# Gated scan, spectral dynamic filter and feed-forward block over images

A Trainium2 kernel in raw Bass, and a series of changes to it. Each change is traced through the code, then its result is given.

The program runs in stages that hand data on through DRAM scratch tensors: group-norm statistics, a gated scan layer, a forward spectrum, a dynamic filter, an inverse spectrum and a feed-forward part. Each stage gives every engine that it uses its own instruction stream, and in most stages a `schedule` function fixes the order in which most streams take their steps, so that one batch loads while another computes. In `inverse_spectrum` the sync engine loads `f_re` and `f_im`, TensorE multiplies along height into `ps_re` and `ps_im` and along width into `ps_x`, and ScalarE and VectorE move the results out of PSUM. Most SBUF buffers there exist twice and alternate by batch as slot `s`. Counting semaphores order all of it: a credit added at the start stands for buffers that are free at first, and each wait names the count at which the producer or the last reader is done.

## The inputs

The reference program's inputs, by name, type and shape:

~~~text
x: float32 [8, 64, 256, 256]
L0_conv_gn_w: float32 [64]
L0_conv_gn_b: float32 [64]
L0_conv_gate_w: float32 [64, 64]
L0_conv_gate_b: float32 [64]
L0_conv_upd_w: float32 [64, 64]
L0_conv_upd_b: float32 [64]
L1_conv_norm1_w: float32 [64]
L1_conv_norm1_b: float32 [64]
L1_conv_fgn1_w: float32 [64, 2, 3, 3]
L1_conv_fgn1_b: float32 [64]
L1_conv_fgn2_w: float32 [1152, 64, 1, 1]
L1_conv_fgn2_b: float32 [1152]
L1_conv_norm2_w: float32 [64]
L1_conv_norm2_b: float32 [64]
L1_conv_ffn1_w: float32 [128, 64, 1, 1]
L1_conv_ffn1_b: float32 [128]
L1_conv_ffn2_w: float32 [64, 128, 1, 1]
L1_conv_ffn2_b: float32 [64]
~~~

## The kernel

This version passes the check below. Parts that the changes do not touch are left out, as marked.

~~~python
import numpy as np
import concourse.bass as bass
from concourse import mybir
from contextlib import ExitStack
FP32 = mybir.dt.float32
BF16 = mybir.dt.bfloat16
I32 = mybir.dt.int32
ALU = mybir.AluOpType
ACT = mybir.ActivationFunctionType
AX = mybir.AxisListType
C = 64
S = 256
HW = S * S
P = 128
KW = S // 2 + 1
GROUPS = 8
TAPS = 9
PW = KW + 2
TILE = 170
TILES = 10
CHUNK = TILE * TILES
CHUNKS = -(-S * PW // CHUNK)
FLAT_OUT = CHUNK * CHUNKS
HALO = 2 * PW + 2
FLAT_IN = FLAT_OUT + HALO
ROWS = 8
SPAN = ROWS * S
BLK = 512
BLKS = SPAN // BLK
NCH = S // ROWS
LNJ = SPAN // P
PACK = 2 * LNJ
PI = float(np.pi)
PI_BELOW = 3.1415925
class Memory:
    def __init__(self, nc, stack):
        self.nc, self.stack = nc, stack
    def sb(self, name, shape, dt=FP32):
        return self.stack.enter_context(self.nc.sbuf_tensor(name, shape, dt))
    def ps(self, name, shape):
        return self.stack.enter_context(self.nc.psum_tensor(name, shape, FP32))
    def sem(self, name):
        return self.stack.enter_context(self.nc.semaphore(name))
    def sems(self, name, n=2):
        return [self.sem(f"{name}_{i}") for i in range(n)]
# ... lines 46 to 75 left out
            def _(sp):
                sp.dma_start(group_avg[:, :], cst["group_avg"]).then_inc(consts, 16)
                for half in range(2):
                    rows = slice(half * C, half * C + C)
                    sp.dma_start(wb[rows, 0:1], cst["gn_w"]).then_inc(consts, 16)
                    sp.dma_start(wb[rows, 1:2], cst["gn_b"]).then_inc(consts, 16)
                with sp.Fori(0, n_pairs) as a:
                    with sp.Fori(0, HW // span // 2) as i:
                        for s in range(2):
                            sp.wait_ge(counted[s], a * (HW // span // 2) + (i + 1))
                            sp.dma_start(x_in[s][:, :], view[a, i * 2 + s, :, :]).then_inc(loaded[s], 16)
                sp.wait_ge(result_ready, 2)
                sp.dma_start(d_scale, scale[:, :]).then_inc(stored, 16)
                sp.dma_start(d_shift, shift[:, :]).then_inc(stored, 16)
                sp.wait_ge(stored, 32)
# ... lines 91 to 126 left out
            def _(pe):
                pe.wait_ge(consts, 5 * 16)
                pe.wait_ge(dev_ready, 1)
                pe.matmul(ps_mean[:, :], group_avg[:, :], dev[:, :], start=True, stop=True).then_inc(mean_ready, 1)
                pe.wait_ge(dev_ready, 2)
                pe.matmul(ps_var[:, :], group_avg[:, :], var_c[:, :], start=True, stop=True).then_inc(var_ready, 1)
            @block.scalar
            def _(act):
                act.wait_ge(std_ready, 1)
                act.wait_ge(var_ready, 1)
                act.activation(std[:, :], ps_var[:, :], ACT.Sqrt, bias=eps[:, 0:1]).then_inc(std_ready, 1)
# ... lines 138 to 153 left out
def gated_scan_layer(nc, x_pairs, n_pairs, cst, d_scale, d_shift, d_y, d_xn):
    with ExitStack() as stack:
# ... lines 156 to 200 left out
        def schedule(eng, start_pair, front, middle, back, tail, lag=2):
            with eng.Fori(0, n_pairs) as a:
                def run(stage, i, position):
                    n = i * 2 + position
                    stage(a, n, position % 2, a * NCH + n, a * half + i + position // 2)
                def step(i, s, complete):
                    run(front, i, s)
                    run(middle, i, s - 1)
                    if complete:
                        run(back, i, s - lag)
                    run(tail, i, s - 1)
                start_pair(a)
                run(front, 0, 0)
                step(0, 1, False)
                for i in range(1, lag - 1):
                    for s in range(2):
                        step(i, s, i * 2 + s >= lag)
                with eng.Fori(lag - 1, half) as i:
                    for s in range(2):
                        step(i, s, True)
                run(middle, half, -1)
                run(back, half, -lag)
                run(tail, half, -1)
                for chunk in range(1 - lag, 0):
                    run(back, half, chunk)
        def nothing(*_):
            pass
        cols = lambda t, b: t[:, b * BLK:(b + 1) * BLK]
# ... lines 229 to 237 left out
        with nc.Block() as block:
            @block.sync
            def _(sp):
                load_layer_norm_constants(sp, cst, center, var_pack, spread32, consts)
                sp.dma_start(scale[:, :], d_scale).then_inc(consts, 16)
                sp.dma_start(shift[:, :], d_shift).then_inc(consts, 16)
                sp.wait_ge(zeroed, 1)
                for h in range(2):
                    r = slice(h * C, h * C + C)
                    sp.dma_start(w_raw[r, 0, r], cst["gate_wT"]).then_inc(consts, 16)
                    sp.dma_start(w_raw[r, 1, r], cst["upd_wT"]).then_inc(consts, 16)
                    sp.dma_start(b_raw[r, :], cst["gate_upd_b"]).then_inc(consts, 16)
                    sp.dma_start(ln_wb[r, 0:1], cst["norm1_w"]).then_inc(consts, 16)
                    sp.dma_start(ln_wb[r, 1:2], cst["norm1_b"]).then_inc(consts, 16)
                def front(a, n, s, k, ks):
                    sp.wait_ge(y_done, k + 1)
                    sp.dma_start(x_in[s][:, :], x_v[a, n, :, :]).then_inc(x_loaded[s], 16)
                schedule(sp, nothing, front, nothing, nothing, nothing)
                for s in range(2):
                    sp.wait_ge(y_stored[s], 16 * n_pairs * half + 16)
                    sp.wait_ge(xn_stored[s], 16 * n_pairs * half + 16)
# ... lines 259 to 344 left out
            def _(pool):
                pool.sem_inc(fed, 2)
                pool.sem_inc(y_done, 2)
                for s in range(2):
                    pool.sem_inc(y_stored[s], 16)
                def front(a, n, s, k, ks):
                    pool.wait_ge(scanned, k + 2)
                    pool.wait_ge(down_done, k + 2)
                    pool.tensor_tensor(by_row(feed), rows(keep[s][:, :]), rows(across[:, :]), ALU.mult).then_inc(fed, 1)
                    pool.wait_ge(down_done, k + 3)
                    pool.wait_ge(y_stored[s], ks * 16 + 16)
                    pool.wait_ge(center_mm, k * BLKS + 1)
                    pool.tensor_tensor(rows(y[s][:, :]), rows(x_in[s][:, :]), by_row(down[s]), ALU.add).then_inc(y_done, 1)
                schedule(pool, nothing, front, nothing, nothing, nothing)
            @block.vector
            def _(dve):
# ... lines 361 to 373 left out
                def start_pair(a):
# ... lines 375 to 387 left out
                    dve.wait_ge(bias_mm, a + 1)
                    dve.tensor_tensor(bias[:, :], b_raw[:, :], ps_gate[0][:, 0:2], ALU.add).then_inc(fold_step, 1)
                    dve.wait_ge(fold_step, a * 3 + 4)
                    dve.tensor_scalar(neg_bias[:, :], bias[:, 0:1], -1.0, None, ALU.mult).then_inc(bias_ready, 1)
                def front(a, n, s, k, ks):
                    for b in range(BLKS):
# ... lines 394 to 397 left out
                        dve.scalar_tensor_tensor(cols(drive, b), ps_upd[b % 2][:, :], bias[:, 1:2], cols(keep[s], b),
                                                 ALU.add, ALU.mult).then_inc(driven, 1)
                    dve.wait_ge(driven, k * BLKS + (BLKS + 2))
                    dve.wait_ge(fed, k + 2)
# ... lines 402 to 405 left out
                def height_scan(a, n, s, k, ks):
# ... lines 407 to 411 left out
                    dve.tensor_tensor_scan(flat(down[s]), flat(gate[s]), flat(feed), 0.0, ALU.mult,
                                           ALU.add).then_inc(down_done, 1)
                def middle(a, n, s, k, ks):
                    dve.wait_ge(std_done, k + 2)
# ... lines 416 to 471 left out
BATCH = 8
LOAD = 4
SIGN = -2 ** 31
def forward_spectrum(nc, d_xn, n_images, cst, d_mp):
    n_batches = n_images * C // BATCH
    with ExitStack() as stack:
# ... lines 478 to 510 left out
        def inner(tile_):
            return tile_[:, :, :, :].rearrange("p c t f -> p (c t) f")[:, :, 1:1 + KW]
        def schedule(eng, batch):
            batch(0, 0, None)
            with eng.Fori(0, n_batches // 2 - 1) as i:
                batch(i * 2 + 1, 1, (i * 2, 0, i))
                batch(i * 2 + 2, 0, (i * 2 + 1, 1, i))
            i = n_batches // 2 - 1
            batch(i * 2 + 1, 1, (i * 2, 0, i))
        last = (n_batches - 1, 1, n_batches // 2 - 1)
        with nc.Block() as block:
            @block.sync
            def _(sp):
                sp.dma_start(forward[:, :, :, :], cst["forward"]).then_inc(consts, 16)
                sp.wait_ge(zeroed, 1)
                with sp.Fori(0, n_border) as j:
                    sp.dma_start(border_v[j, :, 0:PW], zeros[0:C, 0:PW]).then_inc(border, 16)
                    sp.dma_start(border_v[j, :, (S + 1) * PW:FLAT_IN], zeros[0:C, :]).then_inc(border, 16)
                with sp.Fori(0, n_batches) as b:
                    for g in range(2):
                        sp.wait_ge(col_mm, b * BATCH + (g + 1) * LOAD)
                        for t in range(2):
                            sp.dma_start(x_in[g][:, t, :, :], x_v[b, g, t, :, :, :]).then_inc(x_loaded[g], 16)
                sp.wait_ge(border, 32 * n_border)
            @block.tensor
            def _(pe):
# ... lines 537 to 539 left out
                def along_height(b, c):
                    k = b * BATCH + c
                    if c % LOAD == 0:
                        pe.wait_ge(x_loaded[c // LOAD], b * 32 + 32)
                    pe.wait_ge(col_copied, k + 1)
                    pe.wait_ge(col_mirrored, k + 1)
                    for wt in range(2):
                        for t in range(2):
                            ins = pe.matmul(ps_col[c % 2][:, wt, 0:2 * KW],
                                            x_in[c // LOAD][:, t, c % LOAD, wt * P:wt * P + P],
                                            forward[:, t, 0, :], start=(t == 0), stop=(t == 1))
                    ins.then_inc(col_mm, 1)
# ... lines 552 to 572 left out
            def _(act):
# ... lines 574 to 578 left out
                def copy_columns(k, c):
                    act.wait_ge(col_mm, k + (BATCH + 1))
                    act.wait_ge(spec_mm, k + 1)
                    act.activation(by_col[c % 2][:, :, :], ps_col[c % 2][:, :, 0:2 * KW], ACT.Copy).then_inc(col_copied, 1)
                def copy_spectrum(k, c, s, n):
                    act.wait_ge(spec_mm, k + 3)
                    if c == 0:
                        act.wait_ge(phase_done, n)
                    act.activation(spec[s][:, c, :, :], ps_spec[c % 2][:, :, 0:2 * KW], ACT.Identity,
                                   bias=tiny[:, 1:2]).then_inc(spec_copied, 1)
                def polar(step, n, s, ns):
                    re, im = re_im(s)
                    if step == 0:
                        act.wait_ge(spec_copied, n * BATCH + (BATCH + 2))
                        act.wait_ge(phase_done, n + 1)
                        act.activation(work_a[:, :, :], re, ACT.Square)
                        act.activation(work_b[:, :, :], im, ACT.Square).then_inc(squared, 1)
                    elif step == 1:
                        act.wait_ge(summed, n + 1)
                        act.activation(work_b[:, :, :], work_a[:, :, :], ACT.Sqrt).then_inc(rooted, 1)
                    elif step == 3:
                        act.preload_act_table_set("natural_log_exp_and_others")
                        act.wait_ge(divisor, n + 1)
                        act.activation(work_a[:, :, :], work_a[:, :, :], ACT.Ln).then_inc(log_taken, 1)
                        act.wait_ge(log_taken, n + 1)
                        act.activation(work_a[:, :, :], work_a[:, :, :], ACT.Exp, scale=-1.0).then_inc(inverted, 1)
                    elif step == 4:
                        act.wait_ge(rooted, n + 1)
                        act.wait_ge(stored[s], ns * 64 + 16)
                        act.activation(inner(mag[s]), work_b[:, :, :], ACT.Identity, bias=tiny[:, 0:1]).then_inc(mag_done, 1)
                    elif step == 5:
                        act.wait_ge(ratio, n + 1)
                        act.wait_ge(mag_done, n + 1)
                        act.activation(work_b[:, :, :], work_a[:, :, :], ACT.Arctan).then_inc(angle, 1)
                    elif step == 7:
                        act.wait_ge(mag_done, n + 1)
                        act.wait_ge(phase_done, n + 2)
                        for g, plane in enumerate((mag[s], phase[s])):
                            for t in range(2):
                                act.dma_start(rows_v[g, n, t, :, :, :], plane[:, :, t, :]).then_inc(stored[s], 16)
                def batch(n, s, former):
                    for c in range(BATCH):
                        copy_columns(n * BATCH + c, c)
                        if c or former:
                            copy_spectrum(n * BATCH + (c - 1), (c - 1) % BATCH, s if c else 1 - s, n)
# ... lines 624 to 629 left out
                for s in range(2):
                    act.wait_ge(stored[s], n_batches // 2 * 64 + 16)
            @block.gpsimd
            def _(pool):
                for s in range(2):
                    pool.memset(mag[s][:, :, :, :], 0.0)
                    pool.memset(phase[s][:, :, :, :], 0.0)
                pool.memset(zeros[:, :], 0.0).then_inc(zeroed, 1)
                pool.memset(tiny[:, 1:2], 0.0)
                pool.memset(tiny[:, 0:1], 1e-8).then_inc(zeroed, 1)
                def polar(n, s):
                    pool.wait_ge(squared, n + 1)
                    pool.tensor_tensor(work_a[:, :, :], work_a[:, :, :], work_b[:, :, :], ALU.add).then_inc(summed, 1)
                    pool.wait_ge(inverted, n + 1)
                    pool.tensor_tensor(work_a[:, :, :], work_a[:, :, :], re_im(s)[1], ALU.mult).then_inc(ratio, 1)
                with pool.Fori(0, n_batches // 2) as i:
                    for s in range(2):
                        polar(i * 2 + s, s)
            @block.vector
            def _(dve):
# ... lines 650 to 652 left out
                def mirror(k, c):
# ... lines 654 to 659 left out
                    ins.then_inc(col_mirrored, 1)
                def polar(step, n, s, ns):
                    re, im = re_im(s)
                    if step == 2:
# ... lines 664 to 669 left out
                        dve.scalar_tensor_tensor(work_a[:, :, :], work_c[:, :, :], 1e-18, work_b[:, :, :],
                                                 ALU.max, ALU.add).then_inc(divisor, 1)
                    elif step == 3:
                        dve.wait_ge(divisor, n + 1)
                        dve.tensor_scalar(work_c[:, :, :], re, 0.0, PI, ALU.is_lt, ALU.mult).then_inc(half_turn, 1)
                        dve.wait_ge(half_turn, n * 2 + 1)
                        c_int = work_c[:, :, :].bitcast(I32)
                        dve.scalar_tensor_tensor(c_int, im.bitcast(I32), SIGN, c_int,
                                                 ALU.bitwise_and, ALU.bitwise_or).then_inc(half_turn, 1)
                    elif step == 6:
# ... lines 680 to 684 left out
                        dve.wait_ge(half_turn, n * 2 + 2)
                        dve.wait_ge(stored[s], ns * 64 + 16)
                        dve.scalar_tensor_tensor(inner(phase[s]), work_b[:, :, :], 2.0, work_c[:, :, :],
                                                 ALU.mult, ALU.add).then_inc(phase_done, 1)
                def batch(n, s, former):
                    for c in range(BATCH):
# ... lines 691 to 696 left out
def dynamic_filter(nc, d_mp, n_images, cst, d_f):
    WIN = CHUNK + HALO
    N = n_images * CHUNKS
    T3 = 3 * TILE
    STEPS = TILES // 2
    AHEAD = STEPS + 1
    LEAD = 3
    with ExitStack() as stack:
# ... lines 705 to 733 left out
        logits = lambda t: ps_logit[t][:, :, 0:T3]
        def schedule(eng, tile_step, between, after):
            def chunk(n, first=False, left=2):
                for it in range(STEPS):
                    steps_left = left * STEPS + STEPS - 1 - it
                    for t in range(2):
                        tile_step(n, it, t, steps_left)
                    after(n, it, left)
                    if not first:
                        between(n - 1, it)
            chunk(0, first=True)
            with eng.Fori(1, N - 2) as n:
                chunk(n)
            chunk(N - 2, left=1)
            chunk(N - 1, left=0)
            for it in range(STEPS):
                between(N - 1, it)
        def nothing(*_):
            pass
        with nc.Block() as block:
            @block.sync
            def _(sp):
                for h in range(2):
                    sp.dma_start(conv_b[h * C:h * C + C, :], cst["fgn1_b"]).then_inc(consts, 16)
                sp.dma_start(conv_taps[:, :], cst["fgn1_w"]).then_inc(consts, 16)
                sp.dma_start(group_of[:, :], cst["group_of"]).then_inc(consts, 16)
                sp.dma_start(filter_w[0:C, :, :], cst["fgn2_wT"]).then_inc(consts, 16)
                sp.dma_start(filter_w[C:C + 1, :, :], cst["fgn2_bT"]).then_inc(consts, 16)
                sp.dma_start(neg_identity32[:, :], cst["neg_identity"]).then_inc(consts, 16)
                sp.sem_inc(stored, 16)
                def load(n):
                    sp.wait_ge(loaded, n * 32)
                    for g in range(2):
                        sp.dma_start(plane[g * C:g * C + C, bass.ds(n % 3 * WIN, WIN)],
                                     d_mp[g, bass.ds(n // CHUNKS * C, C), bass.ds(n % CHUNKS * CHUNK, WIN)]
                                     ).then_inc(loaded, 16)
                def store(n):
                    sp.wait_ge(result_done, n + 2)
                    sp.wait_ge(stored, n * 32 + 16)
                    for g in range(2):
                        sp.dma_start(d_f[g, bass.ds(n // CHUNKS * C, C), bass.ds(n % CHUNKS * CHUNK, CHUNK)],
                                     turned[g * C:g * C + C, :]).then_inc(stored, 16)
                for n in range(3):
                    load(n)
                sp.wait_ge(window_used, TILES + 2)
                load(3)
                with sp.Fori(1, N - 3) as n:
                    sp.wait_ge(window_used, n * TILES + (TILES + 2))
                    load(n + 3)
                    store(n - 1)
                with sp.Fori(N - 3, N + 1) as n:
                    store(n - 1)
                sp.wait_ge(stored, N * 32 + 16)
            @block.tensor
            def _(pe):
# ... lines 789 to 791 left out
                def convolve(n, it, t):
                    if t == 0:
                        pe.wait_ge(loaded, n * 32 + 32)
                        pe.wait_ge(conv_copied, n * STEPS * 2 + (it * 2 + 2))
                    for shift in range(t * 6, t * 6 + 6):
# ... lines 797 to 801 left out
                def tile_step(n, it, t, steps_left):
                    T = tile_of(n, it, t)
# ... lines 804 to 823 left out
            def _(act):
# ... lines 825 to 828 left out
                def copy_conv(n, it):
                    act.wait_ge(conv_mm, n * STEPS + (it + 1))
                    for odd in range(2):
                        act.activation(hidden[0:C, bass.ds(n % 2 * CHUNK + (it * (2 * TILE) + odd), TILE, 2)],
                                       ps_conv[odd * C:odd * C + C, 0:TILE],
                                       ACT.Identity, bias=conv_b[odd * C:odd * C + C, 0:1]).then_inc(conv_copied, 1)
                def activate(n, lo, hi):
                    h = hidden[0:C, bass.ds(n % 2 * CHUNK + lo * 2 * TILE, (hi - lo) * 2 * TILE)]
                    act.activation(h, h, ACT.Gelu).then_inc(activated, 1)
                def tile_step(n, it, t, steps_left):
                    T = tile_of(n, it, t)
# ... lines 840 to 845 left out
                def between(n, it):
# ... lines 847 to 854 left out
                    elif it == 2:
                        act.wait_ge(filtered, n + 1)
                        act.activation(turned[0:C, :], turned[C:P, :], ACT.Abs).then_inc(quarter_step, 1)
                        act.activation(sums[C:P, 1, bass.ds(base, CHUNK)], sums[0:C, 1, bass.ds(base, CHUNK)],
                                       ACT.Copy).then_inc(trig_done, 1)
                    elif it == 3:
                        act.wait_ge(quarter_step, n + 1)
# ... lines 862 to 879 left out
            def _(pool):
                pool.memset(hidden[C:C + 1, :], 1.0).then_inc(ones_set, 1)
                pool.sem_inc(sum_done, 2)
                def tile_step(n, it, t, steps_left):
                    T = tile_of(n, it, t)
                    w, acc = terms[t], partial[t]
                    pool.wait_ge(exped, T + 3)
                    pool.wait_ge(sum_done, T + 1)
                    pool.tensor_tensor(acc[:, 0, :, :], w[:, 0, 0:4, :], w[:, 0, 4:8, :], ALU.add).then_inc(sum_step, 1)
                    pool.wait_ge(sum_step, T * 3 + 1)
                    pool.wait_ge(halved, T + 1)
                    pool.tensor_tensor(acc[:, :, 0:2, :], acc[:, :, 0:2, :], acc[:, :, 2:4, :], ALU.add).then_inc(sum_step, 1)
                    pool.wait_ge(sum_step, T * 3 + 2)
                    pool.tensor_tensor(acc[:, :, 0, :], acc[:, :, 0, :], acc[:, :, 1, :], ALU.add).then_inc(sum_step, 1)
                    pool.wait_ge(result_done, n)
                    pool.wait_ge(sum_step, T * 3 + 3)
                    pool.tensor_tensor(sums[:, :, bass.ds(n % 2 * CHUNK + at(it, t), TILE)], acc[:, :, 0, :],
                                       w[:, :, 8, :], ALU.add).then_inc(sum_done, 1)
                schedule(pool, tile_step, nothing, nothing)
            @block.vector
            def _(dve):
# ... lines 901 to 921 left out
                def tile_step(n, it, t, steps_left):
                    T = tile_of(n, it, t)
# ... lines 924 to 934 left out
                    dve.wait_ge(window_used, T + 3)
                    dve.tensor_tensor(partial[t][:, 1, :, :], w[:, 1, 0:4, :], w[:, 1, 4:8, :], ALU.add).then_inc(halved, 1)
                def between(n, it):
                    base = n % 2 * CHUNK
                    whole = sums[:, 1, bass.ds(base, CHUNK)]
                    if it == 1:
                        dve.wait_ge(inverted, n + 1)
                        dve.tensor_tensor(whole, whole, sums[:, 0, bass.ds(base, CHUNK)], ALU.mult).then_inc(divided, 1)
                        dve.wait_ge(stored, n * 32 + 16)
                        dve.wait_ge(divided, n + 2)
                        dve.tensor_scalar(turned[C:P, :], sums[C:P, 1, bass.ds(base, CHUNK)], PI_BELOW, -PI_BELOW,
                                          ALU.min, ALU.max).then_inc(filtered, 1)
                    elif it == STEPS - 1:
                        dve.wait_ge(trig_done, n * 2 + 2)
                        dve.tensor_tensor(turned[:, :], turned[:, :], whole, ALU.mult).then_inc(result_done, 1)
                find_max(0, 0)
                schedule(dve, tile_step, between, nothing)
def inverse_spectrum(nc, d_f, n_images, cst, d_x):
    n_batches = n_images * C // LOAD
    with ExitStack() as stack:
        m = Memory(nc, stack)
        f_re = [m.sb(f"is_f_re{s}", [P, 2, LOAD, KW]) for s in range(2)]
        f_im = [m.sb(f"is_f_im{s}", [P, 2, LOAD, KW]) for s in range(2)]
        col_re = [m.sb(f"is_col_re{s}", [P, LOAD, S]) for s in range(2)]
        col_im = [m.sb(f"is_col_im{s}", [P, LOAD, S]) for s in range(2)]
        cos_re, cos_im = (m.sb(f"is_cos_{part}", [P, LOAD, KW]) for part in ("re", "im"))
        image = [m.sb(f"is_image{s}", [P, LOAD, 2, S]) for s in range(2)]
        inverse_h = m.sb("is_inverse_h", [P, 2, 3, S])
        inverse_w = m.sb("is_inverse_w", [P, 2, S])
        ps_re = m.ps("is_ps_re", [P, LOAD, S])
        ps_im = m.ps("is_ps_im", [P, LOAD, S])
        ps_x = m.ps("is_ps_x", [P, LOAD, 2, S])
        consts, loaded, stored = m.sem("is_consts"), m.sems("is_loaded"), m.sems("is_stored")
        re_mm, re_copied, fixed_step, fixed = m.sem("is_re_mm"), m.sem("is_re_copied"), m.sem("is_fixed_step"), m.sem("is_fixed")
        cos_re_copied, cos_im_copied = m.sem("is_cos_re_copied"), m.sem("is_cos_im_copied")
        im_mm, im_copied, x_mm, x_copied = m.sem("is_im_mm"), m.sem("is_im_copied"), m.sem("is_x_mm"), m.sem("is_x_copied")
        f_v = d_f[:, :, 0:S * PW].rearrange("g (n l) (t p w) -> g n t p l w", l=LOAD, p=P, w=PW)
        x_v = d_x.rearrange("(n l) (t p) w -> n t p l w", l=LOAD, p=P)
        def schedule(eng, real, imaginary, image_of):
            real(0, 0, 0)
            with eng.Fori(0, n_batches // 2 - 1) as i:
                for s in range(2):
                    imaginary(i * 2 + s, s, i)
                    real(i * 2 + (s + 1), 1 - s, i + s)
                    image_of(i * 2 + s, s, i)
            i = n_batches // 2 - 1
            imaginary(i * 2, 0, i)
            real(i * 2 + 1, 1, i)
            image_of(i * 2, 0, i)
            imaginary(i * 2 + 1, 1, i)
            image_of(i * 2 + 1, 1, i)
        def nothing(*_):
            pass
        with nc.Block() as block:
            @block.sync
            def _(sp):
                sp.dma_start(inverse_h[:, :, :, :], cst["inverse_h"]).then_inc(consts, 16)
                sp.dma_start(inverse_w[:, :, :], cst["inverse_w"]).then_inc(consts, 16)
                for s in range(2):
                    sp.sem_inc(loaded[s], 16)
                def load(n, s, ns):
                    sp.wait_ge(im_mm, n * 2 + 2)
                    sp.wait_ge(loaded[s], ns * 64 + 16)
                    for g, part in enumerate((f_re, f_im)):
                        for t in range(2):
                            sp.dma_start(part[s][:, t, :, :], f_v[g, n, t, :, :, 0:KW]).then_inc(loaded[s], 16)
                schedule(sp, load, nothing, nothing)
            @block.tensor
            def _(pe):
                pe.sem_inc(im_mm, 4)
                pe.wait_ge(consts, 32)
                def along_height(n, s, out, tables, copied, signal):
                    for c in range(LOAD):
                        if c % 2 == 0:
                            pe.wait_ge(copied, n * 2 + (c // 2 + 1))
                        for table, part in zip(tables, (f_re, f_im)):
                            place, rows = (slice(0, KW), slice(0, KW)) if table == 0 else (slice(KW, S), slice(1, KW - 1))
                            for t in range(2):
                                ins = pe.matmul(out[:, c, place], part[s][:, t, c, 0:P], inverse_h[:, t, table, rows],
                                                start=(t == 0), stop=(t == 1))
                        if c % 2:
                            ins.then_inc(signal, 1)
                def real_part(n, s, ns):
                    pe.wait_ge(loaded[s], ns * 64 + 80)
                    along_height(n, s, ps_re, (0, 1), re_copied, re_mm)
                def imaginary_part(n, s, ns):
                    pe.wait_ge(fixed, n + 1)
                    along_height(n, s, ps_im, (2, 0), im_copied, im_mm)
                def along_width(n, s, ns):
                    for c in range(LOAD):
                        pe.wait_ge(re_copied, n * 2 + (c // 2 + 3))
                        pe.wait_ge(im_copied, n * 2 + (c // 2 + 3))
                        pe.wait_ge(x_copied, n * LOAD + (c + 1))
                        for t in range(2):
                            for ri, part in enumerate((col_re, col_im)):
                                ins = pe.matmul(ps_x[:, c, t, :], part[s][:, c, t * P:t * P + P], inverse_w[:, ri, :],
                                                start=(ri == 0), stop=(ri == 1))
                        ins.then_inc(x_mm, 1)
                schedule(pe, real_part, imaginary_part, along_width)
            @block.scalar
            def _(act):
                act.sem_inc(x_copied, LOAD)
                for s in range(2):
                    act.sem_inc(stored[s], 16)
                def copy_cosines(n, out, source, ready, signal, credits):
                    for b in range(2):
                        chans = slice(2 * b, 2 * b + 2)
                        act.wait_ge(ready, n * 2 + (b + 1 + credits))
                        act.activation(out[:, chans, :], source[:, chans, 0:KW], ACT.Copy).then_inc(signal, 1)
                def real_cosines(n, s, ns):
                    copy_cosines(n, cos_re, ps_re, re_mm, cos_re_copied, 0)
                def imaginary_cosines(n, s, ns):
                    copy_cosines(n, cos_im, ps_im, im_mm, cos_im_copied, 4)
                def copy_x(n, s, ns):
                    act.wait_ge(stored[s], ns * 32 + 16)
                    for c in range(LOAD):
                        act.wait_ge(x_mm, n * LOAD + (c + 1))
                        act.activation(image[s][:, c, :, :], ps_x[:, c, :, :], ACT.Copy).then_inc(x_copied, 1)
                def store(n, s, ns):
                    copy_x(n, s, ns)
                    act.wait_ge(x_copied, n * LOAD + 2 * LOAD)
                    for t in range(2):
                        act.dma_start(x_v[n, t, :, :, :], image[s][:, :, t, :]).then_inc(stored[s], 16)
                schedule(act, real_cosines, imaginary_cosines, store)
                for s in range(2):
                    act.wait_ge(stored[s], n_batches // 2 * 32 + 16)
            @block.vector
            def _(dve):
                dve.sem_inc(re_copied, 2)
                dve.sem_inc(im_copied, 2)
                def rows(n, s, out, cosines, source, ready, signal):
                    for b in range(2):
                        chans = slice(2 * b, 2 * b + 2)
                        even, odd = cosines[:, chans, 1:KW - 1], source[:, chans, KW:S]
                        dve.wait_ge(ready, n * 2 + (b + 1))
                        dve.tensor_copy(out[s][:, chans, 0:KW:KW - 1], cosines[:, chans, 0:KW:KW - 1])
                        dve.tensor_tensor(out[s][:, chans, 1:KW - 1], even, odd, ALU.add)
                        dve.tensor_tensor(out[s][:, chans, KW:S][:, :, ::-1], even, odd, ALU.subtract).then_inc(signal, 1)
                def imaginary_rows(n, s, ns):
                    rows(n, s, col_im, cos_im, ps_im, cos_im_copied, im_copied)
                def real_rows(n, s, ns):
                    dve.wait_ge(x_copied, n * LOAD)
                    rows(n, s, col_re, cos_re, ps_re, cos_re_copied, re_copied)
                    dve.wait_ge(re_mm, n * 2 + 2)
                    dve.tensor_copy(f_im[s][:, :, :, 0], f_re[s][:, :, :, KW - 1])
                    dve.tensor_scalar(f_re[s][:, :, :, 0], f_im[s][:, :, :, KW - 1], -1.0, None, ALU.mult).then_inc(fixed, 1)
                schedule(dve, real_rows, imaginary_rows, nothing)
def feed_forward(nc, d_y, d_x, n_pairs, cst, out_pairs):
    N = n_pairs * NCH
    with ExitStack() as stack:
        m = Memory(nc, stack)
        y = [m.sb(f"ff_y{s}", [P, SPAN]) for s in range(2)]
        x = [m.sb(f"ff_x{s}", [P, SPAN]) for s in range(2)]
        x1 = [m.sb(f"ff_x1{s}", [P, SPAN]) for s in range(2)]
        result = [m.sb(f"ff_result{s}", [P, SPAN]) for s in range(2)]
        square = m.sb("ff_square", [P, SPAN])
        centered = [m.sb(f"ff_centered{s}", [P, SPAN]) for s in range(2)]
        normed = [m.sb(f"ff_normed{i}", [P, BLK]) for i in range(2)]
        hidden = [m.sb(f"ff_hidden{i}", [P, 2, BLK]) for i in range(2)]
        std, rstd = m.sb("ff_std", [PACK, P]), m.sb("ff_rstd", [PACK, P])
        center = m.sb("ff_center", [P, P])
        var_pack = m.sb("ff_var_pack", [P, LNJ, PACK])
        spread32 = m.sb("ff_spread32", [3 * PACK, LNJ, P])
        spread = m.sb("ff_spread", [3 * PACK, LNJ, P], BF16)
        parts = m.sb("ff_parts", [3 * PACK, P], BF16)
# ... lines 1100 to 1122 left out
        n_consts = 5 * 16 + 9 * 16
        def schedule(eng, opening, back, closing, first_closing=None):
            opening(0, 0, 0)
            (first_closing or closing)(0, 0, 0)
            with eng.Fori(0, N // 2 - 1) as i:
                for s in (1, 0):
                    k = i * 2 + (2 - s)
                    ks = i + (1 - s)
                    opening(k, s, ks)
                    back(i * 2 + (1 - s), 1 - s, i)
                    closing(k, s, ks)
            opening(N - 1, 1, N // 2 - 1)
            back(N - 2, 0, N // 2 - 1)
            closing(N - 1, 1, N // 2 - 1)
            back(N - 1, 1, N // 2 - 1)
        def nothing(*_):
            pass
        with nc.Block() as block:
            @block.sync
            def _(sp):
                load_layer_norm_constants(sp, cst, center, var_pack, spread32, consts)
                sp.dma_start(w2[:, :], cst["ffn2_wT"]).then_inc(consts, 16)
                sp.dma_start(b1_raw[:, :], cst["ffn1_b"]).then_inc(consts, 16)
                for h in range(2):
                    r = slice(h * C, h * C + C)
                    sp.dma_start(w1_raw[r, :], cst["ffn1_wT"]).then_inc(consts, 16)
                    sp.dma_start(b2[r, :], cst["ffn2_b"]).then_inc(consts, 16)
                    sp.dma_start(ln_wb[r, 0:1], cst["norm2_w"]).then_inc(consts, 16)
                sp.dma_start(ln_wb[0:C, 1:2], cst["norm2_b"]).then_inc(consts, 16)
                def load(k, s, ks):
                    sp.wait_ge(added, k * BLKS + BLKS)
                    sp.dma_start(y[s][:, :], y_v[k // NCH, k % NCH, :, :]).then_inc(loaded[s], 16)
                    sp.dma_start(x[s][:, :], x_v[k // NCH, k % NCH, :, :]).then_inc(loaded[s], 16)
                schedule(sp, load, nothing, nothing)
                for s in range(2):
                    sp.wait_ge(stored[s], N // 2 * 16 + 16)
            @block.gpsimd
            def _(pool):
                pool.sem_inc(added, 2 * BLKS)
                def add(k, s, ks):
                    pool.wait_ge(loaded[s], ks * 32 + 32)
                    for b in range(BLKS):
                        pool.wait_ge(out_done, k * BLKS + (b + 1))
                        pool.tensor_tensor(cols(x1[s], b), cols(y[s], b), cols(x[s], b), ALU.add).then_inc(added, 1)
                schedule(pool, add, nothing, nothing)
            @block.tensor
# ... lines 1169 to 1217 left out
            def _(act):
# ... lines 1219 to 1221 left out
                def squares(k, s, ks):
                    for b in range(BLKS):
# ... lines 1224 to 1226 left out
                        act.activation(cols(square, b), ps_center[b % 2][:, :], ACT.Square)
                        act.activation(cols(centered[s], b), ps_center[b % 2][:, :], ACT.Copy).then_inc(squared, 1)
                    act.preload_act_table_set("gelu_and_others")
                def deviation(k, s, ks):
# ... lines 1231 to 1234 left out
                def gelus(k, s, ks):
                    for b in range(BLKS):
                        for i in range(2):
                            act.wait_ge(first_mm, k * (2 * BLKS) + (2 * b + i + 4))
                            act.wait_ge(second_mm, k * (2 * BLKS) + (2 * b + i + 1))
                            act.activation(hidden[b % 2][:, i, :], ps_hidden[i][:, :], ACT.Gelu,
                                           bias=b1[:, 0:1]).then_inc(gelu_done, 1)
                def store(k, s):
                    act.wait_ge(out_done, k * BLKS + 3 * BLKS)
                    act.dma_start(out_v[k // NCH, k % NCH, :, :], result[s][:, :]).then_inc(stored[s], 16)
                def deviation_and_store(k, s, ks):
                    deviation(k, s, ks)
                    store(k - 1, 1 - s)
# ... lines 1248 to 1250 left out
            def _(dve):
                dve.sem_inc(norm_done, 2)
                dve.sem_inc(out_done, 2 * BLKS)
                for s in range(2):
                    dve.sem_inc(stored[s], 16)
                dve.memset(eps[:, :], 1e-5).then_inc(prepared, 1)
                dve.wait_ge(consts, n_consts)
                dve.tensor_copy(spread[:, :, :], spread32[:, :, :]).then_inc(prepared, 1)
                dve.tensor_scalar(w1[:, :], w1_raw[:, :], ln_wb[:, 0:1], None, ALU.mult).then_inc(prepared, 1)
                dve.wait_ge(bias_mm, 1)
                dve.tensor_tensor(b1[:, :], ps_var[:, 0:1], b1_raw[:, :], ALU.add).then_inc(prepared, 1)
                def reciprocals(k, s, ks):
                    dve.wait_ge(std_done, k + 1)
                    dve.wait_ge(spread_mm, k * BLKS)
                    spreadable_reciprocals(dve, k, std, rstd, parts, middle_part, part_step, rstd_done)
                def norms(k, s, ks):
                    dve.wait_ge(stored[s], ks * 16 + 16)
                    for step in range(BLKS + 2):
                        b = step
                        if b < BLKS:
                            dve.wait_ge(first_mm, k * (2 * BLKS) + (2 * b + 1))
                            dve.wait_ge(spread_mm, k * BLKS + (b + 1))
                            dve.tensor_tensor(normed[b % 2][:, :], cols(centered[s], b), ps_spread[b % 2][:, :],
                                              ALU.mult).then_inc(norm_done, 1)
                        b = step - 2
                        if b >= 0:
                            dve.wait_ge(second_mm, k * (2 * BLKS) + (2 * b + 6))
                            dve.scalar_tensor_tensor(cols(result[s], b), ps_out[b % 2][:, :], b2[:, 0:1],
                                                     cols(x1[s], b), ALU.add, ALU.add).then_inc(out_done, 1)
                schedule(dve, nothing, norms, reciprocals)
def build_program(nc, args, out):
# ... lines 1282 to 1284 left out
    d_scale = nc.dram_tensor("gn_scale_scratch", (P, n_pairs), FP32).ap()
    d_shift = nc.dram_tensor("gn_shift_scratch", (P, n_pairs), FP32).ap()
    d_y = nc.dram_tensor("y_scratch", (n_pairs, P, HW), FP32).ap()
    d_xn = nc.dram_tensor("xn_scratch", (n_pairs * P, S, S), FP32).ap()
    d_mp = nc.dram_tensor("polar_scratch", (2, n_images * C, FLAT_IN), FP32).ap()
    d_f = nc.dram_tensor("filtered_scratch", (2, n_images * C, FLAT_OUT), FP32).ap()
    d_x = nc.dram_tensor("image_scratch", (n_images * C, S, S), FP32).ap()
# ... lines 1292 to 1316 left out
def kernel(**inputs):
# ... lines 1318 to 1321 left out
    args = {k: nc.dram_tensor(f"in_{k}", v.shape, mybir.dt.from_np(v.dtype), kind="ExternalInput").ap()
            for k, v in arrays.items()}
    out = nc.dram_tensor("out_0", inputs["x"].shape, FP32, kind="ExternalOutput").ap()
# ... lines 1325 to 1328 left out
~~~

## The check

Each version is built for the chip and then run in the instruction-level simulator with its race detector on. The run must end, and the outputs must be finite and agree with the reference within bounds. A version can fail by a data race (a PSUM bank conflict among them), a semaphore race, a deadlock, NaN or inf, wrong values, a read of memory that it has not written, or a refusal by the build. The simulator fills memory that was never written with NaN and refuses most reads of bytes that still belong to an earlier tile.

## Change 1, to the kernel above

~~~diff
--- before.py
+++ after.py
@@ -957,7 +957,6 @@
         f_im = [m.sb(f"is_f_im{s}", [P, 2, LOAD, KW]) for s in range(2)]
         col_re = [m.sb(f"is_col_re{s}", [P, LOAD, S]) for s in range(2)]
         col_im = [m.sb(f"is_col_im{s}", [P, LOAD, S]) for s in range(2)]
-        cos_re, cos_im = (m.sb(f"is_cos_{part}", [P, LOAD, KW]) for part in ("re", "im"))
         image = [m.sb(f"is_image{s}", [P, LOAD, 2, S]) for s in range(2)]
         inverse_h = m.sb("is_inverse_h", [P, 2, 3, S])
         inverse_w = m.sb("is_inverse_w", [P, 2, S])
@@ -966,7 +965,6 @@
         ps_x = m.ps("is_ps_x", [P, LOAD, 2, S])
         consts, loaded, stored = m.sem("is_consts"), m.sems("is_loaded"), m.sems("is_stored")
         re_mm, re_copied, fixed_step, fixed = m.sem("is_re_mm"), m.sem("is_re_copied"), m.sem("is_fixed_step"), m.sem("is_fixed")
-        cos_re_copied, cos_im_copied = m.sem("is_cos_re_copied"), m.sem("is_cos_im_copied")
         im_mm, im_copied, x_mm, x_copied = m.sem("is_im_mm"), m.sem("is_im_copied"), m.sem("is_x_mm"), m.sem("is_x_copied")
         f_v = d_f[:, :, 0:S * PW].rearrange("g (n l) (t p w) -> g n t p l w", l=LOAD, p=P, w=PW)
         x_v = d_x.rearrange("(n l) (t p) w -> n t p l w", l=LOAD, p=P)
@@ -1007,11 +1005,10 @@
                     for c in range(LOAD):
                         if c % 2 == 0:
                             pe.wait_ge(copied, n * 2 + (c // 2 + 1))
-                        for table, part in zip(tables, (f_re, f_im)):
-                            place, rows = (slice(0, KW), slice(0, KW)) if table == 0 else (slice(KW, S), slice(1, KW - 1))
-                            for t in range(2):
-                                ins = pe.matmul(out[:, c, place], part[s][:, t, c, 0:P], inverse_h[:, t, table, rows],
-                                                start=(t == 0), stop=(t == 1))
+                        for t in range(2):
+                            for ri, part in enumerate((f_re, f_im)):
+                                ins = pe.matmul(out[:, c, :], part[s][:, t, c, 0:P], inverse_h[:, t, tables[ri], :],
+                                                start=(t == 0 and ri == 0), stop=(t == 1 and ri == 1))
                         if c % 2:
                             ins.then_inc(signal, 1)
                 def real_part(n, s, ns):
@@ -1033,52 +1030,40 @@
                 schedule(pe, real_part, imaginary_part, along_width)
             @block.scalar
             def _(act):
-                act.sem_inc(x_copied, LOAD)
-                for s in range(2):
-                    act.sem_inc(stored[s], 16)
-                def copy_cosines(n, out, source, ready, signal, credits):
+                act.sem_inc(re_copied, 2)
+                act.sem_inc(im_copied, 2)
+                def copy(n, s, out, source, ready, signal, credits):
                     for b in range(2):
-                        chans = slice(2 * b, 2 * b + 2)
                         act.wait_ge(ready, n * 2 + (b + 1 + credits))
-                        act.activation(out[:, chans, :], source[:, chans, 0:KW], ACT.Copy).then_inc(signal, 1)
-                def real_cosines(n, s, ns):
-                    copy_cosines(n, cos_re, ps_re, re_mm, cos_re_copied, 0)
-                def imaginary_cosines(n, s, ns):
-                    copy_cosines(n, cos_im, ps_im, im_mm, cos_im_copied, 4)
-                def copy_x(n, s, ns):
-                    act.wait_ge(stored[s], ns * 32 + 16)
-                    for c in range(LOAD):
-                        act.wait_ge(x_mm, n * LOAD + (c + 1))
-                        act.activation(image[s][:, c, :, :], ps_x[:, c, :, :], ACT.Copy).then_inc(x_copied, 1)
+                        act.activation(out[s][:, 2 * b:2 * b + 2, :], source[:, 2 * b:2 * b + 2, :],
+                                       ACT.Copy).then_inc(signal, 1)
+                def copy_re(n, s, ns):
+                    act.wait_ge(x_copied, n * LOAD)
+                    copy(n, s, col_re, ps_re, re_mm, re_copied, 0)
+                def copy_im(n, s, ns):
+                    copy(n, s, col_im, ps_im, im_mm, im_copied, 4)
                 def store(n, s, ns):
-                    copy_x(n, s, ns)
                     act.wait_ge(x_copied, n * LOAD + 2 * LOAD)
                     for t in range(2):
                         act.dma_start(x_v[n, t, :, :, :], image[s][:, :, t, :]).then_inc(stored[s], 16)
-                schedule(act, real_cosines, imaginary_cosines, store)
+                schedule(act, copy_re, copy_im, store)
                 for s in range(2):
                     act.wait_ge(stored[s], n_batches // 2 * 32 + 16)
             @block.vector
             def _(dve):
-                dve.sem_inc(re_copied, 2)
-                dve.sem_inc(im_copied, 2)
-                def rows(n, s, out, cosines, source, ready, signal):
-                    for b in range(2):
-                        chans = slice(2 * b, 2 * b + 2)
-                        even, odd = cosines[:, chans, 1:KW - 1], source[:, chans, KW:S]
-                        dve.wait_ge(ready, n * 2 + (b + 1))
-                        dve.tensor_copy(out[s][:, chans, 0:KW:KW - 1], cosines[:, chans, 0:KW:KW - 1])
-                        dve.tensor_tensor(out[s][:, chans, 1:KW - 1], even, odd, ALU.add)
-                        dve.tensor_tensor(out[s][:, chans, KW:S][:, :, ::-1], even, odd, ALU.subtract).then_inc(signal, 1)
-                def imaginary_rows(n, s, ns):
-                    rows(n, s, col_im, cos_im, ps_im, cos_im_copied, im_copied)
-                def real_rows(n, s, ns):
-                    dve.wait_ge(x_copied, n * LOAD)
-                    rows(n, s, col_re, cos_re, ps_re, cos_re_copied, re_copied)
+                dve.sem_inc(x_copied, LOAD)
+                for s in range(2):
+                    dve.sem_inc(stored[s], 16)
+                def fix(n, s, ns):
                     dve.wait_ge(re_mm, n * 2 + 2)
                     dve.tensor_copy(f_im[s][:, :, :, 0], f_re[s][:, :, :, KW - 1])
                     dve.tensor_scalar(f_re[s][:, :, :, 0], f_im[s][:, :, :, KW - 1], -1.0, None, ALU.mult).then_inc(fixed, 1)
-                schedule(dve, real_rows, imaginary_rows, nothing)
+                def copy_x(n, s, ns):
+                    dve.wait_ge(stored[s], ns * 32 + 16)
+                    for c in range(LOAD):
+                        dve.wait_ge(x_mm, n * LOAD + (c + 1))
+                        dve.tensor_copy(image[s][:, c, :, :], ps_x[:, c, :, :]).then_inc(x_copied, 1)
+                schedule(dve, fix, nothing, copy_x)
 def feed_forward(nc, d_y, d_x, n_pairs, cst, out_pairs):
     N = n_pairs * NCH
     with ExitStack() as stack:
~~~

In `inverse_spectrum` each channel becomes one full-width four-matmul group, ScalarE copies `ps_re`/`ps_im` straight to `col_re`/`col_im`, and VectorE keeps the column fix and takes over `copy_x`. Two things are to be checked: whether `inverse_h` with one `start` per channel yields all `S` rows without disturbing the bank's other channel, and whether `copy_re` and `copy_im` overwrite `col_re[s]` and `col_im[s]` only after `along_width` has read them.

`inverse_h` is declared `[P, 2, 3, S]`, and one DMA loads all 256 columns of each table. A channel's four matmuls pair `f_re` with `tables[0]` and `f_im` with `tables[1]`, as `zip` did. Adding and subtracting `even, odd` rested on cosine columns repeating and sine columns changing sign at 256 - h; tables that hold all S columns, as the declared width says, carry that symmetry themselves.

A channel takes 1 KiB, so a bank of `ps_re` holds two. The Trainium skill (PSUM — Partial Sum Buffer) says that a starting matmul clears the bank's written-bits, not its data. The other channel's four matmuls are complete before that start and add nothing later, so its sums stay.

`x_copied` begins at 4 and gains 4 per `copy_x`. `copy_re` waits for `n * LOAD`, which needs batches 0 to n - 2 copied, and each copy waited for the `x_mm` that `along_width` raises on a channel's last matmul. On ScalarE `copy_im` of batch n follows `copy_re` of batch n, behind the same wait. Slot `s` is overwritten only after batch n - 2 was read.

Verdict: it passes the check.

Result: the version passed the check.

## Change 2, on top of change 1

~~~diff
--- before.py
+++ after.py
@@ -991,7 +991,7 @@
                 for s in range(2):
                     sp.sem_inc(loaded[s], 16)
                 def load(n, s, ns):
-                    sp.wait_ge(im_mm, n * 2 + 2)
+                    sp.wait_ge(im_mm, n * 2)
                     sp.wait_ge(loaded[s], ns * 64 + 16)
                     for g, part in enumerate((f_re, f_im)):
                         for t in range(2):
~~~

In `inverse_spectrum` the wait of `load` on `im_mm` drops from `n * 2 + 2` to `n * 2`. Two things are to be checked: whether the matmuls of `imaginary_part` for batch `n - 2` have finished reading `f_re[s]` and `f_im[s]` when `load` overwrites them, and whether the remaining wait on `loaded[s]`, or program order on the sync engine, orders that load after those reads.

`pe.sem_inc(im_mm, 4)` gives a credit of 4, and each `imaginary_part` adds 2. Batch n - 2 is therefore counted at 4 + 2 * (n - 1) = 2n + 2. `load` of batch 2 now asks for 4, which the credit alone supplies, while batch 0, the former user of slot 0, is counted only at 6. The wait covers none of batch 0's matmuls, neither those of `imaginary_part` nor those of `real_part`.

`sp.wait_ge(loaded[s], ns * 64 + 16)` asks for 80 at batch 2: the credit of 16 and the four DMAs of batch 0. That shows the data has landed, not that it has been read. The sync engine's own order is load 0, load 1, load 2, with no other result of TensorE among its waits.

`real_part` of batch 0 becomes ready at the same count, `loaded[0]` at 80. The DMA into `f_re[0]` and the matmuls of `along_height` that read `f_re[0]`, from channel 0 on, are released by one event and have no order. Batch 2's spectrum can enter batch 0's sums, which is a data race on `f_re[0]`.

Verdict: it fails with a data race.

Result: the version failed with a data race.

~~~text
RaceCondition: Single-core race (core 0)
WRITE(is_f_re0) without proper synchronization with prior op READ(is_f_re0) which is PE instruction #40587, but this WRITE is only synchronized with PE instructions through #40586. The current op is SDMA packets on HWDGE queue of SP (qSPDynamicHW) engines 0,1,2,3,4,5,6,7,8,9,10,11,12,13,14,15 (#1162 on engine 0).
Prior Instruction I-6359 :  PE Matmult wait:S[is_re_copied]>=1 out=[dt.float32@is_ps_re_set:[[1024, 128], [1, 256]]] in=[dt.float32@is_inverse_h_set:[[1536, 128], [1, 256]], dt.float32@is_f_re0_set:[[1032, 128], [1, 128]]] start_tensor_calc=True stop_tensor_calc=False tile_size=(128, 128) tile_position=(0, 0) 
[cut]
~~~

## Change 3, on top of change 1

~~~diff
--- before.py
+++ after.py
@@ -597,12 +597,10 @@
                         act.wait_ge(summed, n + 1)
                         act.activation(work_b[:, :, :], work_a[:, :, :], ACT.Sqrt).then_inc(rooted, 1)
                     elif step == 3:
-                        act.preload_act_table_set("natural_log_exp_and_others")
                         act.wait_ge(divisor, n + 1)
                         act.activation(work_a[:, :, :], work_a[:, :, :], ACT.Ln).then_inc(log_taken, 1)
                         act.wait_ge(log_taken, n + 1)
                         act.activation(work_a[:, :, :], work_a[:, :, :], ACT.Exp, scale=-1.0).then_inc(inverted, 1)
-                    elif step == 4:
                         act.wait_ge(rooted, n + 1)
                         act.wait_ge(stored[s], ns * 64 + 16)
                         act.activation(inner(mag[s]), work_b[:, :, :], ACT.Identity, bias=tiny[:, 0:1]).then_inc(mag_done, 1)
@@ -988,15 +986,18 @@
             def _(sp):
                 sp.dma_start(inverse_h[:, :, :, :], cst["inverse_h"]).then_inc(consts, 16)
                 sp.dma_start(inverse_w[:, :, :], cst["inverse_w"]).then_inc(consts, 16)
-                for s in range(2):
-                    sp.sem_inc(loaded[s], 16)
                 def load(n, s, ns):
-                    sp.wait_ge(im_mm, n * 2 + 2)
-                    sp.wait_ge(loaded[s], ns * 64 + 16)
+                    sp.wait_ge(im_mm, n * 2)
                     for g, part in enumerate((f_re, f_im)):
                         for t in range(2):
                             sp.dma_start(part[s][:, t, :, :], f_v[g, n, t, :, :, 0:KW]).then_inc(loaded[s], 16)
-                schedule(sp, load, nothing, nothing)
+                def store(n, s, ns):
+                    sp.wait_ge(x_copied, n * LOAD + 2 * LOAD)
+                    for t in range(2):
+                        sp.dma_start(x_v[n, t, :, :, :], image[s][:, :, t, :]).then_inc(stored[s], 16)
+                schedule(sp, load, nothing, store)
+                for s in range(2):
+                    sp.wait_ge(stored[s], n_batches // 2 * 32 + 16)
             @block.tensor
             def _(pe):
                 pe.sem_inc(im_mm, 4)
@@ -1012,7 +1013,7 @@
                         if c % 2:
                             ins.then_inc(signal, 1)
                 def real_part(n, s, ns):
-                    pe.wait_ge(loaded[s], ns * 64 + 80)
+                    pe.wait_ge(loaded[s], ns * 64 + 64)
                     along_height(n, s, ps_re, (0, 1), re_copied, re_mm)
                 def imaginary_part(n, s, ns):
                     pe.wait_ge(fixed, n + 1)
@@ -1042,13 +1043,7 @@
                     copy(n, s, col_re, ps_re, re_mm, re_copied, 0)
                 def copy_im(n, s, ns):
                     copy(n, s, col_im, ps_im, im_mm, im_copied, 4)
-                def store(n, s, ns):
-                    act.wait_ge(x_copied, n * LOAD + 2 * LOAD)
-                    for t in range(2):
-                        act.dma_start(x_v[n, t, :, :, :], image[s][:, :, t, :]).then_inc(stored[s], 16)
-                schedule(act, copy_re, copy_im, store)
-                for s in range(2):
-                    act.wait_ge(stored[s], n_batches // 2 * 32 + 16)
+                schedule(act, copy_re, copy_im, nothing)
             @block.vector
             def _(dve):
                 dve.sem_inc(x_copied, LOAD)
~~~

The table preload goes, step 4 of ScalarE's `polar` joins step 3, and in `inverse_spectrum` `store` moves to the sync engine, the `loaded` credit is dropped and the `im_mm` wait is lowered. Two things are to be checked: whether `load` overwrites `f_re[s]` and `f_im[s]` only after `imaginary_part` of batch `n - 2` has read them, and whether `loaded[s]` at `ns * 64 + 64` means all four loads landed.

By `schedule` the sync engine runs load 0, load 1, store 0, load 2, store 1. Load n thus follows store n - 2, which waits for `x_copied` to count the credit of 4 and every copy through that batch: 8 for store 0. Those copies waited for `x_mm` of `along_width`, which waited for `im_copied`, and `copy_im` waited for both `im_mm` increments of `imaginary_part`. The chain ends behind the last read of `f_re[s]` and `f_im[s]`, whatever the `im_mm` wait at `n * 2` adds. Load n + 1 stands ahead of store n, so the `real_part` that TensorE runs before `along_width` of n gets its data.

Without the credit `loaded[s]` holds ns * 64 before a load and gains 4 * 16. The next load into the slot stands behind store n, hence behind this `real_part`, so no foreign increment fills the count. `ns * 64 + 64` takes all four DMAs.

In `polar` the moved copy keeps its waits on `rooted` and `stored[s]`, both raised by earlier ScalarE work apart from the credit in `stored[s]`, and the removed preload raised no semaphore.

Verdict: it passes the check.

Result: the version passed the check.

## Change 4, on top of change 1

~~~diff
--- before.py
+++ after.py
@@ -1012,7 +1012,7 @@
                         if c % 2:
                             ins.then_inc(signal, 1)
                 def real_part(n, s, ns):
-                    pe.wait_ge(loaded[s], ns * 64 + 80)
+                    pe.wait_ge(loaded[s], ns * 64 + 64)
                     along_height(n, s, ps_re, (0, 1), re_copied, re_mm)
                 def imaginary_part(n, s, ns):
                     pe.wait_ge(fixed, n + 1)
~~~

In `inverse_spectrum` the wait of `real_part` on `loaded[s]` drops from `ns * 64 + 80` to `ns * 64 + 64`. Two things are to be checked: whether that count, with the `sem_inc` of 16 on `loaded[s]`, means all four DMAs of the batch have landed, and whether every part of `f_re[s]` and `f_im[s]` is written before `along_height` reads it.

`sp.sem_inc(loaded[s], 16)` puts 16 into each `loaded[s]`, and each of the four DMAs of a load adds 16. `load` itself waits for `ns * 64 + 16`, so that is the count before its DMAs, and the count after them is ns * 64 + 80. The new wait lies only 48 above the start, the worth of three DMAs. For batch 0 the sum is 16 + 3 * 16 = 64, with a fourth DMA still outstanding.

The four DMAs fill `f_re[s]` and `f_im[s]` for t = 0 and t = 1, and DMAs of one issuing engine need not complete in issue order, so any three of them can make up the 64. `along_height` reads `part[s][:, t, c, 0:P]` for both parts and both t already in channel 0. Nothing between the wait and these matmuls covers the missing quarter.

Different sets of increments thus satisfy `pe.wait_ge(loaded[s], ns * 64 + 64)`, first on slot 0. That is a semaphore race, and on the chip a matmul may read a quarter that has not landed.

Verdict: it fails with a semaphore race.

Result: the version failed with a semaphore race.

~~~text
SemaphoreRace: PE (I-6362) waits for semaphore $193 is_loaded_0 >= 64, which can be met by SP (I-6268) (incremented it to 16), SP (I-6272) (incremented it to 32), SP (I-6273) (incremented it to 48), SP (I-6274) (incremented it to 64) and also by SP (I-6268) (incremented it to 16), SP (I-6273) (incremented it to 48), SP (I-6274) (incremented it to 64), SP (I-6275) (incremented it to 80): on hardware the wait may pass after either.
~~~

## Change 5, on top of change 3

~~~diff
--- before.py
+++ after.py
@@ -986,8 +986,11 @@
             def _(sp):
                 sp.dma_start(inverse_h[:, :, :, :], cst["inverse_h"]).then_inc(consts, 16)
                 sp.dma_start(inverse_w[:, :, :], cst["inverse_w"]).then_inc(consts, 16)
+                for s in range(2):
+                    sp.sem_inc(loaded[s], 16)
                 def load(n, s, ns):
-                    sp.wait_ge(im_mm, n * 2)
+                    sp.wait_ge(im_mm, n * 2 + 2)
+                    sp.wait_ge(loaded[s], ns * 64 + 16)
                     for g, part in enumerate((f_re, f_im)):
                         for t in range(2):
                             sp.dma_start(part[s][:, t, :, :], f_v[g, n, t, :, :, 0:KW]).then_inc(loaded[s], 16)
~~~

The sync engine of `inverse_spectrum` again adds a credit of 16 to each `loaded[s]`, and `load` waits for `im_mm` at `n * 2 + 2` and for `loaded[s]` at `ns * 64 + 16`. Two things are to be checked: whether the `ns * 64 + 64` wait in `real_part` still covers all four loads, and whether the new waits of `load` can be met in its order with `store`.

`loaded[s]` now starts at 16 through `sp.sem_inc(loaded[s], 16)`, and a load adds 4 * 16 = 64. All four DMAs of batch n have landed at ns * 64 + 80. `real_part` still has `pe.wait_ge(loaded[s], ns * 64 + 64)`. On slot 0 for batch 0 that is 64 = 16 + 3 * 16, so the credit stands in for one whole DMA and any three of the four can pass the wait. `along_height` then reads all four quarters of `f_re[0]` and `f_im[0]`, one of which may still be in flight.

The new waits of `load` can be met. Loads 0 and 1 ask for `im_mm` at 2 and 4, within TensorE's credit of 4, and for `loaded[s]` at 16, the new credit. Load 2 asks for `im_mm` at 6, batch 0's `imaginary_part`, and stands behind store 0, which already needed that batch's `along_width`. It asks for `loaded[0]` at 80, which batch 0's four DMAs reach.

So the streams advance, but the wait in `real_part` on `loaded[0]` can be satisfied by different sets of increments: a semaphore race.

Verdict: it fails with a semaphore race.

Result: the version failed with a semaphore race.

~~~text
SemaphoreRace: PE (I-6396) waits for semaphore $193 is_loaded_0 >= 64, which can be met by SP (I-6264) (incremented it to 16), SP (I-6268) (incremented it to 32), SP (I-6269) (incremented it to 48), SP (I-6270) (incremented it to 64) and also by SP (I-6264) (incremented it to 16), SP (I-6269) (incremented it to 48), SP (I-6270) (incremented it to 64), SP (I-6271) (incremented it to 80): on hardware the wait may pass after either.
~~~

## Change 6, to the kernel above

~~~diff
--- before.py
+++ after.py
@@ -597,7 +597,6 @@
                         act.wait_ge(summed, n + 1)
                         act.activation(work_b[:, :, :], work_a[:, :, :], ACT.Sqrt).then_inc(rooted, 1)
                     elif step == 3:
-                        act.preload_act_table_set("natural_log_exp_and_others")
                         act.wait_ge(divisor, n + 1)
                         act.activation(work_a[:, :, :], work_a[:, :, :], ACT.Ln).then_inc(log_taken, 1)
                         act.wait_ge(log_taken, n + 1)
@@ -998,7 +997,13 @@
                     for g, part in enumerate((f_re, f_im)):
                         for t in range(2):
                             sp.dma_start(part[s][:, t, :, :], f_v[g, n, t, :, :, 0:KW]).then_inc(loaded[s], 16)
-                schedule(sp, load, nothing, nothing)
+                def store(n, s, ns):
+                    sp.wait_ge(x_copied, n * LOAD + 2 * LOAD)
+                    for t in range(2):
+                        sp.dma_start(x_v[n, t, :, :, :], image[s][:, :, t, :]).then_inc(stored[s], 16)
+                schedule(sp, load, nothing, store)
+                for s in range(2):
+                    sp.wait_ge(stored[s], n_batches // 2 * 32 + 16)
             @block.tensor
             def _(pe):
                 pe.sem_inc(im_mm, 4)
~~~

The table preload in `forward_spectrum` is removed, and the sync engine of `inverse_spectrum` gains a `store` of `image[s]` while ScalarE keeps its own. Two things are to be checked: whether each region of `d_x` has one writer, or ordered writers, and whether the `stored[s]` counts in `copy_x` and the final waits mean that every DMA reading `image[s]` has finished.

The new `store` and ScalarE's `store` both write `x_v[n, t, :, :, :]` from `image[s][:, :, t, :]`. For batch 0 both wait for `x_copied` at 8, the credit of 4 and four copies. That one event releases both, and neither waits for the other's DMA: the only count of `stored[0]` behind either is the credit of 16 that `copy_x` took. The DMAs sit on two queues, and the Trainium skill (DMA: Bandwidth & Descriptors) gives order between DMAs only through a waited completion semaphore. The two writes of batch 0's t = 0 half of `d_x` are unordered, a data race.

That pair carries equal bytes; the counts are the graver fault. Each batch now adds 64 to `stored[s]`, but `copy_x` of batch 2 asks for 1 * 32 + 16 = 48. Two of four DMAs reach that while the others may still read `image[0]` as it is overwritten. The final waits count half of the DMAs too. This second fault needs batch 2; the unordered writes appear at batch 0.

Verdict: it fails with a data race.

Result: the version failed with a data race.

~~~text
RaceCondition: Single-core race (core 0)
WRITE(image_scratch) without proper synchronization with prior op WRITE(image_scratch) that updates is_stored_0 to 32, but this WRITE only waited on is_stored_0 >= 16. Both are SDMA packets (numbered per (queue, engine) ring, over the whole run, in the order their producers registered them): prior is packets on HWDGE queue of Activation (qActDynamicHW) engines 0,1,2,3,4,5,6,7,8,9,10,11,12,13,14,15 (#512 on engine 0); current is packets on HWDGE queue of SP (qSPDynamicHW) engines 0,1,2,3,4,5,6,7,8,9,10,11,12,13,14,15 (#1162 on engine 0): different DMA queues, and nothing but a waited semaphore  [cut]
[cut]
~~~

## Change 7, on top of change 3

~~~diff
--- before.py
+++ after.py
@@ -1013,7 +1013,7 @@
                         if c % 2:
                             ins.then_inc(signal, 1)
                 def real_part(n, s, ns):
-                    pe.wait_ge(loaded[s], ns * 64 + 64)
+                    pe.wait_ge(loaded[s], ns * 64 + 80)
                     along_height(n, s, ps_re, (0, 1), re_copied, re_mm)
                 def imaginary_part(n, s, ns):
                     pe.wait_ge(fixed, n + 1)
~~~

In `inverse_spectrum` the wait of `real_part` on `loaded[s]` rises from `ns * 64 + 64` to `ns * 64 + 80`. Two things are to be checked: whether `loaded[s]` can reach that count from the loads issued up to this batch, and whether the next `load` into the same slot can be issued without the results of this `real_part`.

`loaded[s]` has no credit in the version it starts from; only the four DMAs of a load add to it, 16 each. After load 0 `loaded[0]` holds 64 and cannot pass that until the next load into slot 0, which is load 2. `real_part` of batch 0 now waits for 0 * 64 + 80 = 80, so TensorE stops there.

The sync engine's order is load 0, load 1, store 0, load 2. Load 1 goes to `loaded[1]`. Store 0 waits for `x_copied` at 0 * 4 + 2 * 4 = 8, where it holds only the credit of 4. The other 4 come from `copy_x` of batch 0 on VectorE.

VectorE's order is `fix` 0, `fix` 1, `copy_x` 0. `fix` 0 waits for `re_mm` at 2, which the matmuls of `real_part` of batch 0 would add; it holds 0. The circle is closed: TensorE waits for load 2 of the sync engine, which waits in store 0 for VectorE, which waits in `fix` for TensorE. ScalarE's `copy_re` waits for `re_mm` as well. The program deadlocks at batch 0.

Verdict: it deadlocks.

Result: the version deadlocked.

~~~text
DeadlockException: Deadlock detected!
simulate(): machine quiescent with 9 timeline(s) still parked — deadlock:
  Core 0: DVE waits for PE, PE waits for SP, SP waits for DVE.
  The program has branches, so an instruction said to be still to come may never run.
  Core 0: DVE is stuck at I-6793 (TensorCopy, kernel.py:1054): is_re_mm (Sem197) is 0 and must be >= 2. PE I-6384 (Matmult, kernel.py:1011) would add 1, but comes 8 instructions after I-6376, where PE is stuck; 7 more instructions would add to it.
  Core 0: PE is stuck at I-6376 (EventSemaphore, just before kernel.py:1011): is_loaded_0 (Sem193) is 64 and must be >= 80. SP I-6325 (DMACopy, kernel.py:993) would add 16, but comes 6 instructions after I-8359, where SP is stuck; 3 more instructions would add to it.
[cut]
~~~
